# A change to a kernel

A Trainium2 kernel in Tile for eight cores. Each change is traced through the code before it is run; then its result is given, and at the end why.

## The inputs

From the reference program:

~~~python
kernel_name = 'mk_xattn_ffn_d1_seqx_r2_a7e938'
~~~

The reference program's inputs, by name, type and shape, before any split over the cores:

~~~text
x: bfloat16 [8, 1024, 512]
ctx_1024: bfloat16 [8, 64, 512]
L0_xattn_Wq: bfloat16 [512, 512]
L0_xattn_bq: bfloat16 [512]
L0_xattn_Wk: bfloat16 [512, 512]
L0_xattn_bk: bfloat16 [512]
L0_xattn_Wv: bfloat16 [512, 512]
L0_xattn_bv: bfloat16 [512]
L0_xattn_Wo: bfloat16 [512, 512]
L0_xattn_bo: bfloat16 [512]
L0_ffn_w_freq_real: bfloat16 [512, 512]
L0_ffn_w_freq_imag: bfloat16 [512, 512]
L0_ffn_bias: bfloat16 [512]
~~~

## The kernel

This version passes the check below.

~~~python
import ml_dtypes
import numpy as np
from concourse import bass, mybir
from concourse.libnrt import ArmIdentity, get_fabric
BF = mybir.dt.bfloat16
F32 = mybir.dt.float32
ET = mybir.EngineType
AF = mybir.ActivationFunctionType
OP = mybir.AluOpType
D = 512
ISQ = 1.0 / float(np.sqrt(32.0))
WS = ("Wq", "Wk", "Wv", "Wo")
PE_COL = 1.0 / 1950
R_LO, R_HI = 1e-30, 1e20
XN_ENG = {"DVE": 0.33}
def input_shard_spec():
    return {"L0_xattn_" + k: (("core_a", "core_b"), "hbm") for k in WS}
def rank0_of(arm):
    base = arm.logical - arm.logical % 8
    for k in range(128):
        a = ArmIdentity(k, n=128)
        if a.logical == base:
            return a.pa
def dft_tables():
    n = np.arange(D)
    ang = 2.0 * np.pi * (np.outer(n, n) % D) / D
    c, s = np.cos(ang), np.sin(ang)
    c1, s1 = c.copy(), s.copy()
    c1[0], s1[0] = 0.0, 0.0
    f1 = np.zeros((8, 128, 4, 192))
    for r in range(8):
        rows = np.array([t * 128 + 16 * r + i for t in range(4) for i in range(16)])
        blk = np.concatenate([c1[:, rows], s1[:, rows], -c1[:, rows]], axis=1)
        f1[r] = blk.reshape(4, 128, 192).transpose(1, 0, 2)
    f2 = np.concatenate([c[:, 0:257], s[:, 1:256]], axis=1).reshape(4, 128, D).transpose(1, 0, 2) / D
    return f1.astype(ml_dtypes.bfloat16), f2.astype(ml_dtypes.bfloat16)
class Op:
    def __init__(self, name, engs, fn, deps=(), prio=0.0, ready=0.0, alloc=None, uses=()):
        self.name, self.engs, self.fn, self.prio, self.ready = name, engs, fn, prio, ready
        self.deps, self.alloc, self.uses = list(deps), alloc, list(uses)
CHUNKS = [(0, 2), (2, 2), (4, 1), (5, 1), (6, 1), (7, 1)]
ORDER = """
    warm0 wWq wWk st0 wWqe:A wWv wWke:A st1 wWo rs00 warm1 wWve:D rs01 wWoe:D xn0 warm2 loads bW xn1 xT0 tWq st3 bq
    xT1 ctx xT1e:A xT0e:D tWk bqe ctxe0 st2 q01 ctxe1 rs1 q00 tWv qe01:D xn3 k xn2 qe00:A tWo xT3 ke0 xT2 ke1 v
    xT2e:D xT3e:A tW s02 ve1 s00 ex02 q11 ve0 ex00 s01 qe11:A s03 q10 ex03 ex01 s13 s12 qe10:A xb1 av1 A0 nm1 ex12
    s10 ex13 s11 A1 xb3 ex10 av0 ex11 st4 aT1 A2 xb5 aT1e:D A3 rs2 st5 wo1 Ae:A xn4 xb6 rs3 nm0 xT4 M xT4e:A xn5 xb2
    re1 xT5 av3 Me xT5e:A q20 rb1 xb7 x1T1 q31 nm3 aT0 q30 Mall qe31:D qe20:A aT3 x1T1e:D aT0e:A av2 qe30:D s20
    aT3e:A xc1 s32 nm2 s30 ex20 wo3 ex30 st7 ex32 aT2 q21 re3 aT2e:A xb0 f10 rs5 xc3 st6 qe21:A x1T3 xb4 rb3 wo2 xn7
    fi10 xT7 x1T3e:A re2 s22 xT7e:A av5 f30 xc2 rs4 nm5 rb2 q50 fi30 q51 ex22 xn6 aT5 qe50:D qe51:A x1T2 aT5e:D av4
    s50 x1T2e:A nm4 s52 ex50 wo5 ex52 aT4 re5 av7 aT4e:A f20 xc5 rb5 nm7 x1T5 wo4 fi20 x1T5e:A aT7 re4 f50 aT7e:A
    xc4 rb4 x1T4 fi50 wo7 x1T4e:D xT6 re7 f40 xT6e:A xc7 rb7 q40 fi40 q41 qe40:D x1T7 qe41:A wo0 x1T7e:D s40 re0 s42
    ex40 f70 xc0 ex42 x1T0 fi70 f7256 rb0 x1T0e:D av6 fi7256 f00 nm6 guard aT6 aT6e:A fi00 wo6 re6 xc6 x1T6 rb6
    x1T6e:D f6256 f60 fi6256 fi60
"""
def kernel(tc, ins, outs):
    nc = tc.nc
    out = outs[0]
    x = ins["x"]
    ctx = ins["ctx_1024"]
    fab = get_fabric()
    f1_np, f2_np = dft_tables()
    ident_d = nc.inline_tensor(np.eye(128).astype(ml_dtypes.bfloat16), name="ident_c")
    f1_d = nc.inline_tensor(f1_np.reshape(8, 128, 768), name="f1_c")
    f2_d = nc.inline_tensor(f2_np.reshape(128, 2048), name="f2_c")
    pid = nc.partition_id([ET.SP])
    with (
        tc.sbuf_pool(name="const", bufs=1) as cp,
        tc.sbuf_pool(name="work", bufs=4) as wp,
        tc.sbuf_pool(name="slow", bufs=1) as zp,
        tc.psum_pool(name="psm", bufs=6) as psm,
        tc.psum_pool(name="psa", bufs=1) as psa,
    ):
        ident = cp.tile([128, 128], BF, name="ident")
        wn = {k: cp.tile([128, 256], BF, name=f"n{k}") for k in WS}
        ws = {k: cp.tile([128, 2, 128], BF, name=f"s{k}") for k in WS}
        ctxn = cp.tile([64, D], BF, name="ctxn")
        xp = [cp.tile([128, 1, D], BF, name=f"x{j}") for j in range(2)]
        xp += [cp.tile([128, 2, D], BF, name=f"xp{c}") for c in range(1, 4)]
        xt = [xp[0][:, 0, :], xp[1][:, 0, :]] + [xp[2 + c][:, u, :] for c in range(3) for u in range(2)]
        wr = cp.tile([128, 4, D], BF, name="wr")
        wi = cp.tile([128, 4, D], BF, name="wi")
        f1 = cp.tile([128, 4, 192], BF, name="f1")
        f2 = cp.tile([128, 4, D], BF, name="f2")
        brow = {k: cp.tile([1, D], BF, name="b" + k) for k in ("bq",)}
        bbc = {k: cp.tile([128, D], BF, name="b" + k) for k in ("bv", "bo", "fb")}
        def wload(eng, k):
            eng.dma_start(out=wn[k][:], in_=ins["L0_xattn_" + k][:, :])
        def xload(eng, i):
            n = 1 if i < 2 else 2
            j = i if i < 2 else 2 * (i - 1)
            eng.dma_start(out=xp[i][:], in_=x[bass.ds(pid, 1), j * 128:(j + n) * 128, :].rearrange("a (c p) i -> p (a c) i", p=128))
        def row(nm):
            return ins[nm][:].rearrange("(a n) -> a n", a=1)
        nc.scalar.dma_start(out=ident[:], in_=ident_d[:, :])
        wload(nc.scalar, "Wq")
        wload(nc.scalar, "Wk")
        wload(nc.gpsimd, "Wv")
        wload(nc.gpsimd, "Wo")
        for k in ("bq",):
            nc.gpsimd.dma_start(out=brow[k][:], in_=row("L0_xattn_" + k))
        xload(nc.sync, 0)
        xload(nc.sync, 1)
        nc.sync.dma_start(out=ctxn[:], in_=ctx[bass.ds(pid, 1), :, :].rearrange("a k d -> k (a d)"))
        xload(nc.sync, 2)
        def late_loads(e):
            def load(out, in_):
                d = nc.sync.dma_start(out=out, in_=in_)
                for k in WS:
                    tc.add_manual_dep(d.ins, evac[k].ins.name,
                                      mybir.DependencyInfo(mybir.DependencyClass.Sync, mybir.DependencyReason.DATA),
                                      reason="the weights go first")
            def fl(t, name):
                load(t[:], ins[name][:, :].rearrange("(c p) i -> p c i", p=128))
            def xl(i):
                j = 2 * (i - 1)
                load(xp[i][:], x[bass.ds(pid, 1), j * 128:(j + 2) * 128, :].rearrange("a (c p) i -> p (a c) i", p=128))
            load(bbc["bv"][:], row("L0_xattn_bv").to_broadcast([128, D]))
            load(f1[:].rearrange("p a b -> p (a b)"), f1_d[bass.ds(pid, 1), :, :].rearrange("a p f -> p (a f)"))
            fl(wr, "L0_ffn_w_freq_real")
            fl(wi, "L0_ffn_w_freq_imag")
            load(bbc["bo"][:], row("L0_xattn_bo").to_broadcast([128, D]))
            load(f2[:].rearrange("p a b -> p (a b)"), f2_d[:, :])
            xl(3)
            load(bbc["fb"][:], row("L0_ffn_bias").to_broadcast([128, D]))
            xl(4)
        nc.scalar.preload_act_table_set("natural_log_exp_and_others")
        eps = cp.tile([128, 1], F32, name="eps")
        nc.gpsimd.memset(eps[:], 1e-5)
        ones = cp.tile([1, 128], BF, name="ones")
        nc.gpsimd.memset(ones[:], 1.0)
        junk = cp.tile([128, D], BF, name="junk")
        warm = cp.tile([128, D], BF, name="warm")
        nc.vector.memset(warm[:], 0.0)
        kbd = cp.tile([128, 4, 2, 128], BF, name="kbd")
        nc.vector.memset(kbd[:], 0.0)
        vbd = cp.tile([128, 8, 66], BF, name="vbd")
        nc.vector.memset(vbd[:], 0.0)
        nc.vector.memset(vbd[0:64, :, 32:33], 1.0)
        nc.vector.memset(vbd[64:128, :, 65:66], 1.0)
        Mall = cp.tile([128, 4, D], BF, name="Mall")
        mine = cp.tile([64, D], BF, name="mine")
        stage = [cp.tile([128, D], BF, name=f"st{j}") for j in range(8)]
        land = cp.tile([128, 7, 8, D], BF, name="land")
        xb = [cp.tile([128, D], BF, name=f"xb{j}") for j in range(8)]
        wT = {k: cp.tile([128, 4, 2, 2, 128], BF, name="t" + k) for k in WS}
        ctxT = cp.tile([128, 4, 2, 64], BF, name="ctxT")
        bqc = cp.tile([128, 4], F32, name="bqc")
        AT = cp.tile([128, 4, 128], BF, name="AT")
        ps, sb, evac = {}, {}, {}
        ops = []
        def new(pool, key, shape, dt):
            if pool == "psa":
                ps[key] = psa.tile(shape, dt, name="psa_t")
                return ps[key]
            n = int(np.prod(shape[1:]))
            ap = psm.tile([128, D], F32, name="psm_t")[:]
            if dt == BF:
                ap = ap.bitcast(BF)
            ap = ap[0:shape[0], 0:n]
            if len(shape) == 3:
                ap = ap.rearrange("p (a b) -> p a b", a=shape[1])
            ps[key] = ap
            return ap
        def add(name, engs, cost, fn, deps=(), prio=0.0, ready=0.0, alloc=None, uses=()):
            if isinstance(engs, str):
                engs = {engs: cost}
            if alloc:
                alloc = (alloc, name)
                uses = [name] + list(uses)
            ops.append(Op(name, engs, fn, deps, prio, ready, alloc, uses))
        def move(e, o, i):
            return nc.vector.tensor_copy(o, i) if e == "DVE" else nc.scalar.copy(o, i)
        EVB = {"DVE": 0.34, "ACT": 0.48}
        def transpose_op(name, rows, dst, deps, prio, ready=0.0, cols=128):
            def pe(e):
                t = new("psm", name, [128, 4, cols], BF)
                for i, r in enumerate(rows()):
                    nc.tensor.transpose(t[:, i, :], r, ident[0:cols, 0:cols])
            add(name, "PE", cols * 4 * PE_COL, pe, deps, prio, ready, alloc="psm")
            add(name + "e", EVB, 0, lambda e: move(e, dst(), ps[name][:]), [name], prio, uses=[name])
        def warm_pe(e, n=6):
            t = new("psm", "warm0", [128, D], F32) if n == 6 else ps["warm0"]
            for _ in range(n):
                nc.tensor.matmul(t, lhsT=warm[:, 0:128], rhs=warm[:], start=True, stop=True)
        add("warm0", "PE", 2.7, warm_pe, [], -20, 0.4, alloc="psm")
        add("warm1", "PE", 1.0, lambda e: warm_pe(e, 4), ["wWo"], -20, uses=["warm0"])
        add("warm2", "PE", 0.45, lambda e: warm_pe(e, 2), ["wWo"], -20, uses=["warm0"])
        for w, k in enumerate(WS):
            def w_pe(e, k=k):
                t = new("psm", "w" + k, [128, 2, 128], BF)
                for i in range(2):
                    nc.tensor.transpose(t[:, i, :], wn[k][:, i * 128:(i + 1) * 128], ident[:])
            add("w" + k, "PE", 0.22, w_pe, [], ready=(3.1, 3.3, 3.8, 4.4)[w], alloc="psm")
            add("w" + k + "e", {"DVE": .22, "ACT": .33}, 0,
                lambda e, k=k: evac.__setitem__(k, move(e, ws[k][:], ps["w" + k])), ["w" + k], uses=["w" + k])
        def w_bcast(e):
            with tc.collective(replica_groups=[list(range(8))], shared_outs=[wT[k][:] for k in WS], sems=4) as cc:
                incs = [cc.remote_dma_broadcast_einops(wT[k][:].rearrange("p a b t o -> p (a b) (t o)"),
                                                       ws[k][:].rearrange("p t o -> p (t o)"), remote_sem=cc.sems[n],
                                                       repeat="R p f -> S p R f") for n, k in enumerate(WS)]
                for n, k in enumerate(WS):
                    cc.wait_inc(cc.sems[n], incs[n], acquire=[wT[k][:]])
        add("bW", "POOL", 0.2, w_bcast, ["w" + k + "e" for k in WS])
        for n, k in enumerate(WS):
            add("t" + k, "DMA", 1.45 if n else 1.2, lambda e: None, ["t" + WS[n - 1] if n else "bW"])
        add("loads", "SP", 0.0, late_loads, ["w" + k + "e" for k in WS])
        add("tW", "POOL", 0.1, lambda e: None, ["tWo"])
        def ctx_pe(e):
            t = new("psm", "ctx", [128, 4, 64], BF)
            for i in range(4):
                nc.tensor.transpose(t[:, i, :], ctxn[:, i * 128:(i + 1) * 128], ident[0:64, 0:64])
        add("ctx", "PE", 0.22, ctx_pe, [], -8.4, 4.8, alloc="psm")
        add("ctxe0", {"ACT": .28}, 0, lambda e: move(e, ctxT[:, :, 0, :], ps["ctx"][:]), ["ctx"], -9, uses=["ctx"])
        add("ctxe1", {"ACT": .28}, 0, lambda e: move(e, ctxT[:, :, 1, :], ps["ctx"][:]), ["ctx"], -9, uses=["ctx"])
        def bq_pe(e):
            t = new("psm", "bq", [128, 4], F32)
            for i in range(4):
                nc.tensor.matmul(t[:, i:i + 1], lhsT=brow["bq"][:, i * 128:(i + 1) * 128], rhs=ones[:, 0:1],
                                 start=True, stop=True)
        add("bq", "PE", 0.18, bq_pe, [], -8.4, 4.8, alloc="psm")
        add("bqe", "DVE", 0.1, lambda e: nc.vector.tensor_copy(bqc[:], ps["bq"][:]), ["bq"], -9, uses=["bq"])
        def k_pe(e):
            t = new("psm", "k", [128, 4, 64], F32)
            for o in range(4):
                for i in range(4):
                    nc.tensor.matmul(t[:, o, :], lhsT=wT["Wk"][:, o, i // 2, i % 2, :], rhs=ctxT[:, i, 0, :],
                                     start=(i == 0), stop=(i == 3))
        def k_evac(hs):
            def fn(e):
                for h in hs:
                    dst = kbd[32 * h:32 * h + 32, :, h // 2, (h % 2) * 64:(h % 2) * 64 + 64]
                    src = ps["k"][32 * h:32 * h + 32, :, :]
                    if e == "ACT":
                        nc.scalar.mul(dst, src, ISQ)
                    else:
                        nc.vector.tensor_scalar(dst, src, ISQ, None, OP.mult)
            return fn
        add("k", "PE", 0.6, k_pe, ["ctxe0"] + ["tWk"], -7, alloc="psm")
        add("ke0", "DVE", 0.7, k_evac((0, 2)), ["k"], -7, uses=["k"])
        add("ke1", "ACT", 0.75, k_evac((1, 3)), ["k"], -7, uses=["k"])
        def v_pe(e):
            t = new("psm", "v", [128, D], F32)
            for i in range(4):
                nc.tensor.matmul(t[:], lhsT=ctxT[:, i, :, :].rearrange("p a k -> p (a k)"), rhs=wT["Wv"][:, :, i // 2, i % 2, :],
                                 start=(i == 0), stop=(i == 3))
        def v_evac(h):
            def half(t, p):
                return t[p].rearrange("p (u a d) -> p u a d", u=8, a=2)[:, :, h, :]
            p = slice(64 * h, 64 * h + 64)
            nc.vector.tensor_tensor(vbd[p, :, 33 * h:33 * h + 32], half(ps["v"], p), half(bbc["bv"], p), OP.add)
        add("v", "PE", 2048 * PE_COL, v_pe, ["ctxe0", "ctxe1"] + ["tWv"], 5, alloc="psm")
        for h in range(2):
            add(f"ve{h}", "DVE", 0.35, lambda e, h=h: v_evac(h), ["v"], 5, 11.5, uses=["v"])
        def spec1(k):
            def fn(e):
                if k == 0:
                    new("psm", "A0", [128, 4, 128], F32)
                for d in range(4):
                    nc.tensor.matmul(ps["A0"][:, k, :], lhsT=wr[:, d, k * 128:(k + 1) * 128], rhs=f1[:, d, 0:128],
                                     start=(d == 0), stop=False)
                for d in range(4):
                    nc.tensor.matmul(ps["A0"][:, k, :], lhsT=wi[:, d, k * 128:(k + 1) * 128], rhs=f1[:, d, 64:192],
                                     start=False, stop=(d == 3))
            return fn
        for k in range(4):
            add(f"A{k}", "PE", 1024 * PE_COL, spec1(k), [f"A{k - 1}"] if k else [], 6 + .1 * k, 15.1,
                alloc=None if k else "psm", uses=[] if not k else ["A0"])
        add("Ae", {"DVE": .6, "ACT": .48}, 0, lambda e: move(e, AT[:], ps["A0"][:]), ["A3"], 6, uses=["A0"])
        def spec2(e):
            t = new("psm", "M", [64, D], F32)
            for a, (lo, hi) in enumerate(((0, 257), (257, 512))):
                for k in range(4):
                    nc.tensor.matmul(t[:, lo:hi], lhsT=AT[:, k, a * 64:(a + 1) * 64], rhs=f2[:, k, lo:hi],
                                     start=(k == 0), stop=(k == 3))
        qs = cp.tile([64, 256], F32, name="qs")
        def spec_e(e):
            p = ps["M"]
            nc.vector.tensor_copy(qs[:, 0:255], p[:, 257:512])
            nc.vector.tensor_copy(mine[:, 0:257:256], p[:, 0:257:256])
            nc.vector.tensor_tensor(mine[:, 1:256], p[:, 1:256], qs[:, 0:255], OP.add)
            nc.vector.tensor_tensor(mine[:, 511:256:-1], p[:, 1:256], qs[:, 0:255], OP.subtract)
        def bcast(e):
            with tc.collective(replica_groups=[list(range(8))], shared_outs=[Mall[:]], sems=1) as cc:
                inc = cc.remote_dma_broadcast_einops(Mall[:], mine[:], remote_sem=cc.sems[0],
                                                     repeat="R (t i) c -> S (R i) t c",
                                                     sizes={"t": 4, "i": 16})
                cc.wait_inc(cc.sems[0], inc, acquire=[Mall[:]])
        add("M", "PE", 2048 * PE_COL, spec2, ["Ae"], 6, 16.9, alloc="psm")
        add("Me", "DVE", 1.12, spec_e, ["M"], 6, uses=["M"])
        add("Mall", "POOL", 3.2, bcast, ["Me"], 6)
        XREADY = (3.5, 4.3, 5.5, 5.5, 17.6, 17.6, 19.0, 19.0)
        T = 4.7
        CH = list(CHUNKS)
        chunk_of = {j0 + u: (c, u) for c, (j0, n) in enumerate(CH) for u in range(n)}
        def st1(e, c, u, j):
            st = wp.tile([128, 6], F32, name="st")
            nc.vector.bn_stats(st[:], xt[j])
            nc.vector.bn_aggr(sb["mv", c][:, u, :], st[:])
        def rs1(e, c, lo, hi):
            rs = sb["rs", c][:, lo:hi, :]
            nc.scalar.activation(rs, sb["mv", c][:, lo:hi, 1:2], AF.Ln, bias=eps[:])
            nc.scalar.activation(rs, rs, AF.Exp, scale=-0.5)
        def xn(e, c, u, j):
            sb["xn", j] = wp.tile([128, D], BF, name="xn")
            eng = nc.vector if e == "DVE" else nc.gpsimd
            eng.tensor_scalar(sb["xn", j][:], xt[j], sb["mv", c][:, u, 0:1], sb["rs", c][:, u, :],
                              OP.subtract, OP.mult)
        def xb_f(e, j):
            nc.gpsimd.tensor_tensor(xb[j][:], xt[j], bbc["bo"][:], OP.add)
        def q_pe(e, c, n, h):
            t = new("psm", f"q{c}{h}", [128, 2, n], F32)
            for a in range(2):
                o = 2 * h + a
                for i in range(4):
                    nc.tensor.matmul(t[:, a, :], lhsT=wT["Wq"][:, o, i // 2, i % 2, :],
                                     rhs=sb["xT", c][:, i, :], start=(i == 0), stop=(i == 3))
        def q_ev(e, c, n, h):
            t, d = ps[f"q{c}{h}"], sb["qT", c][:, 2 * h:2 * h + 2, :]
            if e == "DVE":
                nc.vector.tensor_tensor(d, t, bqc[:, 2 * h:2 * h + 2].unsqueeze(2).to_broadcast([128, 2, n]), OP.add)
            else:
                for a in range(2):
                    nc.scalar.activation(d[:, a, :], t[:, a, :], AF.Identity, bias=bqc[:, 2 * h + a:2 * h + a + 1])
        def s_pe(e, c, n, o, w):
            t = new("psm", f"s{c}{o}", [128, 2 * w, n], F32)
            for a in range(2 * w):
                nc.tensor.matmul(t[:, a, :], lhsT=kbd[:, o + a // 2, a % 2, :], rhs=sb["qT", c][:, o + a // 2, :],
                                 start=True, stop=True)
        def s_ex(e, c, o, w):
            nc.scalar.activation(sb["ex", c][:, 2 * o:2 * o + 2 * w, :], ps[f"s{c}{o}"], AF.Exp)
        for c, (j0, nt) in enumerate(CH):
            b, n = j0 * T, nt * 128
            bl, bq_ = (-7, -7.6) if c == 0 else (b, b)
            sb["mv", c] = cp.tile([128, nt, 2], F32, name=f"mv{c}")
            sb["rs", c] = cp.tile([128, nt, 1], F32, name=f"rs{c}")
            sb["xT", c] = cp.tile([128, 4, n], BF, name=f"xT{c}")
            sb["qT", c] = cp.tile([128, 4, n], BF, name=f"qT{c}")
            sb["ex", c] = cp.tile([128, 8, n], BF, name=f"ex{c}")
            for u in range(nt):
                j = j0 + u
                add(f"st{j}", "DVE", 0.8, lambda e, c=c, u=u, j=j: st1(e, c, u, j), ["xn1"] if j > 1 else [], bl - 3, XREADY[j])
                add(f"xn{j}", XN_ENG, 0, lambda e, c=c, u=u, j=j: xn(e, c, u, j), [f"rs{c}" + (str(u) if c == 0 else "")], bl - 2.5)
                add(f"xb{j}", "POOL", 1.35, lambda e, j=j: xb_f(e, j), [], b + 8, max(XREADY[j], 15.6))
                transpose_op(f"xT{j}",
                             lambda j=j: [sb["xn", j][:, i * 128:(i + 1) * 128] for i in range(4)],
                             lambda c=c, u=u: sb["xT", c][:, :, u * 128:u * 128 + 128], [f"xn{j}"], bl - 1.5)
            if c == 0:
                for u in range(2):
                    add(f"rs{c}{u}", "ACT", 0.43, lambda e, c=c, u=u: rs1(e, c, u, u + 1), [f"st{u}"])
            else:
                add(f"rs{c}", "ACT", 0.43, lambda e, c=c, nt=nt: rs1(e, c, 0, nt), [f"st{j0 + u}" for u in range(nt)])
            for h in range(2):
                add(f"q{c}{h}", "PE", 8 * n * PE_COL, lambda e, c=c, n=n, h=h: q_pe(e, c, n, h),
                    [f"xT{j0 + u}e" for u in range(nt)] + ["tWq"], bq_ + h, alloc="psm")
                add(f"qe{c}{h}", {"DVE": .06 + .27 * nt, "ACT": .4 + .16 * nt}, 0,
                    lambda e, c=c, n=n, h=h: q_ev(e, c, n, h), [f"q{c}{h}", "bqe"], bq_ + h, uses=[f"q{c}{h}"])
            w = 2 // nt
            for o in range(0, 4, w):
                add(f"s{c}{o}", "PE", 2 * w * n * PE_COL, lambda e, c=c, n=n, o=o, w=w: s_pe(e, c, n, o, w),
                    [f"qe{c}{o // 2}", "ke0", "ke1"], b + 1 + o * .5, alloc="psm")
                add(f"ex{c}{o}", "ACT", 0.48, lambda e, c=c, o=o, w=w: s_ex(e, c, o, w),
                    [f"s{c}{o}"], b + 1 + o * .5, uses=[f"s{c}{o}"])
        def av(e, j):
            t = new("psa", f"av{j}", [128, 2, 512], F32)
            c, o = chunk_of[j][0], chunk_of[j][1] * 128
            for u in range(8):
                nc.tensor.matmul(t[:, u // 4, (u % 4) * 66:(u % 4) * 66 + 66], lhsT=sb["ex", c][:, u, o:o + 128],
                                 rhs=vbd[:, u, :], start=True, stop=True)
        rcs = cp.tile([128, 8, 2, 8], F32, name="rcs")
        okl = cp.tile([128, 128], F32, name="okl")
        okh = cp.tile([128, 128], F32, name="okh")
        nok = cp.tile([128, 1], F32, name="nok")
        bad = cp.tile([128, 1], F32, name="bad")
        landb = cp.tile([128, 7], F32, name="landb")
        badb = cp.tile([128, 8], BF, name="badb")
        nc.gpsimd.memset(landb[:], 0.0)
        def norm(e, j):
            pv = ps[f"av{j}"][:, :, 0:264].rearrange("p a (h e) -> p a h e", e=33)
            rc = rcs[:, j, :, :].unsqueeze(3)
            nc.vector.reciprocal(rc, pv[:, :, :, 32:33])
            at = sb["at", j] = wp.tile([128, D], BF, name="at")
            nc.vector.tensor_tensor(at[:].rearrange("p (a h e) -> p a h e", a=2, h=8), pv[:, :, :, 0:32],
                                    rc.to_broadcast([128, 2, 8, 32]), OP.mult)
        def wo(e, j):
            t = new("psm", f"wo{j}", [128, D], F32)
            for i in range(4):
                nc.tensor.matmul(t[:], lhsT=sb["aT", j][:, i, :], rhs=wT["Wo"][:, :, i // 2, i % 2, :], start=(i == 0), stop=(i == 3))
        def resid(e, j):
            sb["x1", j] = wp.tile([128, D], BF, name="x1")
            sm = sb["sm", j] = wp.tile([128, 1], F32, name="sm")
            nc.vector.scalar_tensor_tensor(sb["x1", j][:], ps[f"wo{j}"][:], 1.0, xb[j][:], OP.mult, OP.add, accum_out=sm[:])
        def x1b(e, j):
            sb["x1b", j] = wp.tile([128, D], BF, name="x1b")
            nc.vector.tensor_tensor(sb["x1b", j][:], sb["x1", j][:], bbc["fb"][:], OP.add)
        def rs2(e, j):
            rs = sb["rs2", j] = wp.tile([128, 1], F32, name="rs2")
            em = wp.tile([128, 1], F32, name="em")
            sq = wp.tile([128, 1], F32, name="sq")
            nc.scalar.activation(em[:], sb["sm", j][:], AF.Square, scale=1.0 / D)
            nc.scalar.activation(em[:], em[:], AF.Identity, scale=-1.0, bias=eps[:])
            nc.scalar.activation(junk[:], sb["x1", j][:], AF.Square, accum_out=sq[:])
            nc.scalar.activation(rs[:], sq[:], AF.Ln, scale=1.0 / D, bias=em[:])
            nc.scalar.activation(rs[:], rs[:], AF.Exp, scale=-0.5)
        def tr_dst(nm, j):
            sb[nm, j] = wp.tile([128, 4, 128], BF, name=nm)
            return sb[nm, j][:]
        def parts(j):
            return [(0, 512)] if j < 6 else [(0, 256), (256, 512)]
        def ffn(e, j, lo, hi):
            t = new("psm", f"f{j}{lo}", [128, D], F32)
            for i in range(4):
                nc.tensor.matmul(t[:, lo:hi], lhsT=sb["x1T", j][:, i, :], rhs=Mall[:, i, lo:hi], start=(i == 0), stop=(i == 3))
        def final(e, j, lo, hi):
            nc.vector.scalar_tensor_tensor(stage[j][:, lo:hi], ps[f"f{j}{lo}"][:, lo:hi], sb["rs2", j][:],
                                           sb["x1b", j][:, lo:hi], OP.mult, OP.add)
        for j in range(8):
            b, c = j * T + 4, chunk_of[j][0]
            add(f"av{j}", "PE", 528 * PE_COL, lambda e, j=j: av(e, j), ["ve0", "ve1"] + [f"ex{c}{o}" for o in range(0, 4, 2 // CH[c][1])],
                b, alloc="psa")
            add(f"nm{j}", "DVE", 0.89, lambda e, j=j: norm(e, j), [f"av{j}"], b, uses=[f"av{j}"])
            transpose_op(f"aT{j}", lambda j=j: [sb["at", j][:, i * 128:(i + 1) * 128] for i in range(4)],
                         lambda j=j: tr_dst("aT", j), [f"nm{j}"], b + 1)
            add(f"wo{j}", "PE", 2048 * PE_COL, lambda e, j=j: wo(e, j), [f"aT{j}e"] + ["tWo"],
                b + 2, alloc="psm")
            add(f"re{j}", "DVE", 0.62, lambda e, j=j: resid(e, j), [f"wo{j}", f"xb{j}"], b + 2, uses=[f"wo{j}"])
            add(f"rb{j}", "ACT", 1.25, lambda e, j=j: rs2(e, j), [f"re{j}"], b + 3)
            add(f"xc{j}", "DVE", 0.34, lambda e, j=j: x1b(e, j), [f"re{j}"], b + 3.5)
            transpose_op(f"x1T{j}", lambda j=j: [sb["x1", j][:, i * 128:(i + 1) * 128] for i in range(4)],
                         lambda j=j: tr_dst("x1T", j), [f"re{j}"], b + 3)
            for lo, hi in parts(j):
                add(f"f{j}{lo}", "PE", 4 * (hi - lo) * PE_COL, lambda e, j=j, lo=lo, hi=hi: ffn(e, j, lo, hi),
                    [f"x1T{j}e", "Mall"], b + 4, alloc="psm")
                add(f"fi{j}{lo}", "DVE", 0.1 + 0.56 * (hi - lo) / 512, lambda e, j=j, lo=lo, hi=hi: final(e, j, lo, hi),
                    [f"f{j}{lo}", f"rb{j}", f"xc{j}"], b + 4, uses=[f"f{j}{lo}"])
        def guard(e):
            rv = rcs[:].rearrange("p j a h -> p (j a h)")
            nc.vector.tensor_scalar(okl[:], rv, R_LO, None, OP.is_ge)
            nc.vector.scalar_tensor_tensor(okh[:], rv, R_HI, okl[:], OP.is_le, OP.mult)
            nc.vector.tensor_reduce(nok[:], okh[:], mybir.AxisListType.X, OP.add)
            nc.vector.tensor_scalar(bad[:], nok[:], -1.0, 128.0, OP.mult, OP.add)
            nc.vector.tensor_copy(badb[:, 7:8], bad[:])
        add("guard", "DVE", 1.2, guard, [f"nm{j}" for j in range(8)], 7 * T + 7.2)
        steps = {o.name: o for o in ops}
        done = set()
        with tc.manual_schedule(engines={ET.PE, ET.DVE, ET.Activation, ET.Pool}):
            for tok in ORDER.split():
                n, _, e = tok.partition(":")
                o = steps[n]
                assert done.issuperset(o.deps), n
                o.fn({"D": "DVE", "A": "ACT", "": next(iter(o.engs))}[e])
                done.add(n)
        assert len(done) == len(ops)
        last = [n for n in ORDER.split() if n[:2] == "fi" or n == "guard"]
        pieces = [(int(n[2]), int(n[3:]), hi) for n in last if n != "guard" for lo, hi in parts(int(n[2])) if lo == int(n[3:])]
        flag_at = min(last.index("guard") + 1, len(pieces))
        with tc.collective(replica_groups=[list(range(8))], shared_outs=[land[:], landb[:]], sems=len(pieces) + 1) as cc:
            sems = cc.sems
            for arm in tc.SwitchCoreId(engines=[ET.Pool], n=128):
                r = arm.logical % 8
                d = rank0_of(arm)
                if r != 0:
                    m = fab.get_dma_mask(arm.pa.rid, int(arm.pa.se_id), d.rid, int(d.se_id))
                    for n, (j, lo, hi) in enumerate(pieces + [(None, 0, 0)]):
                        if n == flag_at:
                            cc.remote_dma(landb[:, r - 1:r], bad[:], remote_sem=sems[-1],
                                          pid=d.pnc, routing_id=d.rid, dma_engine_mask=m)
                        if j is None:
                            break
                        cc.remote_dma(land[:, r - 1, j, lo:hi], stage[j][:, lo:hi], remote_sem=sems[n],
                                      pid=d.pnc, routing_id=d.rid, dma_engine_mask=m)
                else:
                    cc.wait_entry_barrier(synchronizes=[land[:], landb[:]])
                    for n, (j, lo, hi) in enumerate(pieces + [(None, 0, 0)]):
                        if n == flag_at:
                            cc.wait_inc(sems[-1], 80, acquire=[landb[:]])
                        if j is None:
                            break
                        cc.wait_inc(sems[n], 80, acquire=[land[:, :, j, lo:hi]])
        for arm in tc.SwitchCoreId(engines=[ET.SP], n=128):
            if arm.logical % 8 == 0:
                for j, lo, hi in pieces:
                    nc.sync.dma_start(out=out[0, j * 128:(j + 1) * 128, lo:hi], in_=stage[j][:, lo:hi])
                    nc.sync.dma_start(out=out[1:8, j * 128:(j + 1) * 128, lo:hi].rearrange("b p d -> p b d"),
                                      in_=land[:, :, j, lo:hi])
        onec = cp.tile([128, 1], BF, name="onec")
        nc.gpsimd.memset(onec[:], 1.0)
        nc.vector.tensor_copy(badb[:, 0:7], landb[:])
        pf = psm.tile([128, D], F32, name="psm_t")
        nc.tensor.matmul(pf[0:1, 0:8], lhsT=onec[:], rhs=badb[:], start=True, stop=True)
        cnt = cp.tile([1, 1], F32, name="cnt")
        flag = cp.tile([1, 1], mybir.dt.int32, name="flag")
        nc.vector.tensor_reduce(cnt[:], pf[0:1, 0:8], mybir.AxisListType.X, OP.add)
        nc.vector.tensor_scalar(flag[:], cnt[:], 0.0, None, OP.is_gt)
        unsafe = nc.values_load(flag[0:1, 0:1], engines=[ET.SP, ET.PE, ET.DVE, ET.Activation, ET.Pool], min_val=0, max_val=1)
        with tc.If(unsafe > 0):
            with tc.For_i(0, 8, 1) as bi:
                nc.sync.dma_start(out=ctxn[:], in_=ctx[bass.ds(bi, 1), :, :].rearrange("a k d -> k (a d)"))
                ctx_pe("")
                for a in range(2):
                    nc.vector.tensor_copy(ctxT[:, :, a, :], ps["ctx"])
                k_pe("")
                k_evac((0, 1, 2, 3))("DVE")
                v_pe("")
                v_evac(0)
                v_evac(1)
                with tc.For_i(0, 1024, 128) as ti:
                    xz = xp[0][:, 0, :]
                    nc.sync.dma_start(out=xz, in_=x[bass.ds(bi, 1), bass.ds(ti, 128), :].rearrange("a p i -> p (a i)"))
                    xt[0] = xz
                    CH[0] = (0, 1)
                    for k in ("xT", "qT", "ex"):
                        sb[k, 0] = sb[k, 5]
                    st1("DVE", 0, 0, 0)
                    st1("DVE", 0, 1, 0)
                    rs1("ACT", 0, 0, 2)
                    xn("DVE", 0, 0, 0)
                    xb_f("POOL", 0)
                    def flip(dst, src):
                        t = new("psm", "flip", [128, 4, 128], BF)
                        for i in range(4):
                            nc.tensor.transpose(t[:, i, :], src[:, i * 128:(i + 1) * 128], ident[:])
                        nc.vector.tensor_copy(dst, t)
                    flip(sb["xT", 0][:], sb["xn", 0][:])
                    for h in range(2):
                        q_pe("", 0, 128, h)
                        q_ev("ACT", 0, 128, h)
                    sc = psa.tile([128, 2, 512], F32, name="psa_t")
                    for o in range(4):
                        nc.tensor.matmul(sc[:, o // 2, (o % 2) * 256:(o % 2) * 256 + 256], lhsT=sb["qT", 0][:, o, :],
                                         rhs=kbd[:, o, :, :].rearrange("p a k -> p (a k)"), start=True, stop=True)
                    mx = zp.tile([128, 16], F32, name="mx")
                    sh = wr[:].rearrange("p a b -> p (a b)").bitcast(F32).rearrange("p (h k) -> p h k", k=64)
                    pz = wi[:].rearrange("p a b -> p (a b)")[:, 0:1024]
                    sv = sc[:].rearrange("p a (h k) -> p (a h) k", k=64)
                    nc.vector.tensor_reduce(mx[:], sv, mybir.AxisListType.X, OP.max)
                    nc.vector.tensor_tensor(sh, sv, mx[:].unsqueeze(2).to_broadcast([128, 16, 64]), OP.subtract)
                    nc.scalar.activation(pz, sh.rearrange("p h k -> p (h k)"), AF.Exp)
                    for g in range(2):
                        flip(sb["ex", 0][:, 4 * g:4 * g + 4, :], pz[:, g * 512:(g + 1) * 512])
                    av("", 0)
                    norm("", 0)
                    sb["aT", 0] = wp.tile([128, 4, 128], BF, name="aT")
                    flip(sb["aT", 0][:], sb["at", 0][:])
                    wo("", 0)
                    resid("", 0)
                    rs2("", 0)
                    x1b("", 0)
                    sb["x1T", 0] = wp.tile([128, 4, 128], BF, name="x1T")
                    flip(sb["x1T", 0][:], sb["x1", 0][:])
                    ffn("", 0, 0, 512)
                    oz = stage[0] = xp[1][:, 0, :]
                    final("", 0, 0, 512)
                    nc.sync.dma_start(out=out[bass.ds(bi, 1), bass.ds(ti, 128), :].rearrange("a p i -> p (a i)"), in_=oz)
~~~

## The check

Each version is built for the chip and then run in the instruction-level simulator with its race detector on. The run must end, and the outputs must be finite and agree with the reference within bounds. A version can fail by a data race, a semaphore race, a deadlock, NaN or inf, wrong values, a read of memory that it has not written, or a refusal by the build. The simulator fills memory that was never written with NaN and refuses most reads of bytes that still belong to an earlier tile. Tile gives a tile its slot at its first write; tiles of one tag take their slots in the order in which the code first writes them, while other ready work may be reordered; a deadlock over slots is found when the kernel is built.

## Change 1, to the kernel above

~~~diff
--- before.py
+++ after.py
@@ -38,19 +38,19 @@
     def __init__(self, name, engs, fn, deps=(), prio=0.0, ready=0.0, alloc=None, uses=()):
         self.name, self.engs, self.fn, self.prio, self.ready = name, engs, fn, prio, ready
         self.deps, self.alloc, self.uses = list(deps), alloc, list(uses)
-CHUNKS = [(0, 2), (2, 2), (4, 1), (5, 1), (6, 1), (7, 1)]
+CHUNKS = [(0, 1), (1, 1), (2, 2), (4, 1), (5, 1), (6, 1), (7, 1)]
 ORDER = """
-    warm0 wWq wWk st0 wWqe:A wWv wWke:A st1 wWo rs00 warm1 wWve:D rs01 wWoe:D xn0 warm2 loads bW xn1 xT0 tWq st3 bq
-    xT1 ctx xT1e:A xT0e:D tWk bqe ctxe0 st2 q01 ctxe1 rs1 q00 tWv qe01:D xn3 k xn2 qe00:A tWo xT3 ke0 xT2 ke1 v
-    xT2e:D xT3e:A tW s02 ve1 s00 ex02 q11 ve0 ex00 s01 qe11:A s03 q10 ex03 ex01 s13 s12 qe10:A xb1 av1 A0 nm1 ex12
-    s10 ex13 s11 A1 xb3 ex10 av0 ex11 st4 aT1 A2 xb5 aT1e:D A3 rs2 st5 wo1 Ae:A xn4 xb6 rs3 nm0 xT4 M xT4e:A xn5 xb2
-    re1 xT5 av3 Me xT5e:A q20 rb1 xb7 x1T1 q31 nm3 aT0 q30 Mall qe31:D qe20:A aT3 x1T1e:D aT0e:A av2 qe30:D s20
-    aT3e:A xc1 s32 nm2 s30 ex20 wo3 ex30 st7 ex32 aT2 q21 re3 aT2e:A xb0 f10 rs5 xc3 st6 qe21:A x1T3 xb4 rb3 wo2 xn7
-    fi10 xT7 x1T3e:A re2 s22 xT7e:A av5 f30 xc2 rs4 nm5 rb2 q50 fi30 q51 ex22 xn6 aT5 qe50:D qe51:A x1T2 aT5e:D av4
-    s50 x1T2e:A nm4 s52 ex50 wo5 ex52 aT4 re5 av7 aT4e:A f20 xc5 rb5 nm7 x1T5 wo4 fi20 x1T5e:A aT7 re4 f50 aT7e:A
-    xc4 rb4 x1T4 fi50 wo7 x1T4e:D xT6 re7 f40 xT6e:A xc7 rb7 q40 fi40 q41 qe40:D x1T7 qe41:A wo0 x1T7e:D s40 re0 s42
-    ex40 f70 xc0 ex42 x1T0 fi70 f7256 rb0 x1T0e:D av6 fi7256 f00 nm6 guard aT6 aT6e:A fi00 wo6 re6 xc6 x1T6 rb6
-    x1T6e:D f6256 f60 fi6256 fi60
+    warm0 wWk st0 wWq wWke:A wWqe:A wWv wWo warm1 wWve:D rs0 st1 wWoe:A xn0 bq bqe bW tWq tWk tWv ctx xT0 rs1 xn1
+    st2 ctxe0 xT0e:A xT1 xT1e:D loads st3 ctxe1 q01 qe01:D rs2 q00 q11 q10 qe00:A k ke1 xn3 xT3 xT3e:A xn2 qe11:D
+    qe10:D xT2 ke0 xb1 v s10 s00 ve1 xb2 s02 xT2e:A q20 ex00 s12 ve0 ex02 av0 nm0 q21 ex10 qe20:A s21 s20 qe21:D tWo
+    ex12 ex21 ex20 xb4 av1 A0 A1 s23 aT0 aT0e:A nm1 aT1 aT1e:A A2 st4 A3 s22 tW Ae:A st5 wo1 st6 xb5 rs3 xn4 rs4
+    ex23 M xT4 ex22 re1 rb1 x1T1 xn5 xb0 Me st7 xT5 xT4e:A xT5e:A wo0 rs5 x1T1e:A re0 av2 nm2 q31 qe31:D xn6 q30
+    qe30:A xc0 q41 qe41:A q40 qe40:D av3 s32 ex32 xc1 aT2 rs6 aT2e:D s30 nm3 Mall ex30 f10 fi10 x1T0 s42 av4 nm4 s40
+    wo2 xT6 rb0 x1T0e:D re2 ex42 aT4 aT4e:D ex40 xn7 f00 xT6e:A fi00 rb2 q50 xc2 av5 x1T2 q51 nm5 wo4 re4 xc4 qe50:A
+    s50 aT5 x1T2e:A qe51:A ex50 s52 ex52 f20 fi20 xT7 aT5e:A av6 x1T4 wo5 xT7e:A x1T4e:A xb6 nm6 f40 re5 aT6 xc5 rb4
+    fi40 aT6e:D rb5 q60 qe60:D aT3 q61 x1T5 x1T5e:A wo6 f50 qe61:A re6 aT3e:A x1T6 s62 xc6 ex62 xb7 fi50 s60 wo3
+    ex60 rb6 x1T6e:D xb3 re3 av7 nm7 f60 fi60 x1T3 f6256 fi6256 x1T3e:A aT7 aT7e:D xc3 f30 rb3 fi30 wo7 re7 xc7 rb7
+    x1T7+11 x1T7e:D f70+7 guard fi70 f7256 fi7256
 """
 def kernel(tc, ins, outs):
     nc = tc.nc
@@ -146,7 +146,7 @@
         ctxT = cp.tile([128, 4, 2, 64], BF, name="ctxT")
         bqc = cp.tile([128, 4], F32, name="bqc")
         AT = cp.tile([128, 4, 128], BF, name="AT")
-        ps, sb, evac = {}, {}, {}
+        ps, sb, evac, pad = {}, {}, {}, {}
         ops = []
         def new(pool, key, shape, dt):
             if pool == "psa":
@@ -154,6 +154,8 @@
                 return ps[key]
             n = int(np.prod(shape[1:]))
             ap = psm.tile([128, D], F32, name="psm_t")[:]
+            for _ in range(pad.get(key, 0)):
+                nc.tensor.matmul(ap[:, 0:128], lhsT=warm[:, 0:128], rhs=warm[:, 0:128], start=True, stop=True)
             if dt == BF:
                 ap = ap.bitcast(BF)
             ap = ap[0:shape[0], 0:n]
@@ -176,21 +178,20 @@
                 t = new("psm", name, [128, 4, cols], BF)
                 for i, r in enumerate(rows()):
                     nc.tensor.transpose(t[:, i, :], r, ident[0:cols, 0:cols])
-            add(name, "PE", cols * 4 * PE_COL, pe, deps, prio, ready, alloc="psm")
+            add(name, "PE", cols * 4 * PE_COL, pe, list(deps) + (["warm1"] if name == "xT0" else []), prio, ready, alloc="psm")
             add(name + "e", EVB, 0, lambda e: move(e, dst(), ps[name][:]), [name], prio, uses=[name])
         def warm_pe(e, n=6):
             t = new("psm", "warm0", [128, D], F32) if n == 6 else ps["warm0"]
             for _ in range(n):
                 nc.tensor.matmul(t, lhsT=warm[:, 0:128], rhs=warm[:], start=True, stop=True)
         add("warm0", "PE", 2.7, warm_pe, [], -20, 0.4, alloc="psm")
-        add("warm1", "PE", 1.0, lambda e: warm_pe(e, 4), ["wWo"], -20, uses=["warm0"])
-        add("warm2", "PE", 0.45, lambda e: warm_pe(e, 2), ["wWo"], -20, uses=["warm0"])
+        add("warm1", "PE", 1.0, lambda e: warm_pe(e, 4), ["wWo", "warm0"], -20, uses=["warm0"])
         for w, k in enumerate(WS):
             def w_pe(e, k=k):
                 t = new("psm", "w" + k, [128, 2, 128], BF)
                 for i in range(2):
                     nc.tensor.transpose(t[:, i, :], wn[k][:, i * 128:(i + 1) * 128], ident[:])
-            add("w" + k, "PE", 0.22, w_pe, [], ready=(3.1, 3.3, 3.8, 4.4)[w], alloc="psm")
+            add("w" + k, "PE", 0.22, w_pe, ["warm0"], ready=(3.1, 3.3, 3.8, 4.4)[w], alloc="psm")
             add("w" + k + "e", {"DVE": .22, "ACT": .33}, 0,
                 lambda e, k=k: evac.__setitem__(k, move(e, ws[k][:], ps["w" + k])), ["w" + k], uses=["w" + k])
         def w_bcast(e):
@@ -339,16 +340,12 @@
             for u in range(nt):
                 j = j0 + u
                 add(f"st{j}", "DVE", 0.8, lambda e, c=c, u=u, j=j: st1(e, c, u, j), ["xn1"] if j > 1 else [], bl - 3, XREADY[j])
-                add(f"xn{j}", XN_ENG, 0, lambda e, c=c, u=u, j=j: xn(e, c, u, j), [f"rs{c}" + (str(u) if c == 0 else "")], bl - 2.5)
+                add(f"xn{j}", XN_ENG, 0, lambda e, c=c, u=u, j=j: xn(e, c, u, j), [f"rs{c}"], bl - 2.5)
                 add(f"xb{j}", "POOL", 1.35, lambda e, j=j: xb_f(e, j), [], b + 8, max(XREADY[j], 15.6))
                 transpose_op(f"xT{j}",
                              lambda j=j: [sb["xn", j][:, i * 128:(i + 1) * 128] for i in range(4)],
                              lambda c=c, u=u: sb["xT", c][:, :, u * 128:u * 128 + 128], [f"xn{j}"], bl - 1.5)
-            if c == 0:
-                for u in range(2):
-                    add(f"rs{c}{u}", "ACT", 0.43, lambda e, c=c, u=u: rs1(e, c, u, u + 1), [f"st{u}"])
-            else:
-                add(f"rs{c}", "ACT", 0.43, lambda e, c=c, nt=nt: rs1(e, c, 0, nt), [f"st{j0 + u}" for u in range(nt)])
+            add(f"rs{c}", "ACT", 0.43, lambda e, c=c, nt=nt: rs1(e, c, 0, nt), [f"st{j0 + u}" for u in range(nt)])
             for h in range(2):
                 add(f"q{c}{h}", "PE", 8 * n * PE_COL, lambda e, c=c, n=n, h=h: q_pe(e, c, n, h),
                     [f"xT{j0 + u}e" for u in range(nt)] + ["tWq"], bq_ + h, alloc="psm")
@@ -444,13 +441,15 @@
         done = set()
         with tc.manual_schedule(engines={ET.PE, ET.DVE, ET.Activation, ET.Pool}):
             for tok in ORDER.split():
-                n, _, e = tok.partition(":")
+                n, _, k = tok.partition("+")
+                n, _, e = n.partition(":")
+                pad[n] = int(k or 0)
                 o = steps[n]
                 assert done.issuperset(o.deps), n
                 o.fn({"D": "DVE", "A": "ACT", "": next(iter(o.engs))}[e])
                 done.add(n)
         assert len(done) == len(ops)
-        last = [n for n in ORDER.split() if n[:2] == "fi" or n == "guard"]
+        last = [n.partition("+")[0] for n in ORDER.split() if n[:2] == "fi" or n == "guard"]
         pieces = [(int(n[2]), int(n[3:]), hi) for n in last if n != "guard" for lo, hi in parts(int(n[2])) if lo == int(n[3:])]
         flag_at = min(last.index("guard") + 1, len(pieces))
         with tc.collective(replica_groups=[list(range(8))], shared_outs=[land[:], landb[:]], sems=len(pieces) + 1) as cc:
@@ -509,10 +508,10 @@
                     xt[0] = xz
                     CH[0] = (0, 1)
                     for k in ("xT", "qT", "ex"):
-                        sb[k, 0] = sb[k, 5]
+                        sb[k, 0] = sb[k, 6]
                     st1("DVE", 0, 0, 0)
-                    st1("DVE", 0, 1, 0)
-                    rs1("ACT", 0, 0, 2)
+                    st1("DVE", 0, 0, 0)
+                    rs1("ACT", 0, 0, 1)
                     xn("DVE", 0, 0, 0)
                     xb_f("POOL", 0)
                     def flip(dst, src):
~~~

### Trace

1. Hunks in order.
- `CHUNKS`: chunk (0,2) splits into (0,1) and (1,1), so there are seven chunks; shapes of `mv`, `rs`, `xT`, `qT`, `ex` and all chunk-indexed op names shift.
- `ORDER`: rewritten; this sets first-write order in `psm` (6 slots), `psa` (1 slot) and the `wp` tags (4 slots each).
- `pad` dict, and pad matmuls in `new` into fp32 columns 0:128 of a fresh `psm_t`.
- `xT0` gains the dep `warm1`; `warm2` is removed; `w*` gain the dep `warm0`.
- `xn{j}` depends on `rs{c}`; the split `rs00/rs01` is removed.
- Token parser for `+k`; `last` strips it.
- Slow path: `sb[k, 6]`, `st1` twice on u=0, `rs1(…, 0, 1)`.

2. Chunk map. j0→c0, j1→c1, j2 and j3→c2, j4→c3, j5→c4, j6→c5, j7→c6. Chunk 2 has w=1 and needs s20..s23; the others have w=2 and need s{c}0 and s{c}2. `q_pe` fills [128,2,128] or [128,2,256], and `s_pe` fills 4×128 or 2×256 fp32, each at most one bank. Names such as `rs2` and `s20` stay unique.

3. Does `assert done.issuperset(o.deps)` hold?
- Start: warm0 precedes every w*; warm1 follows wWo; xT0 follows warm1; bW and loads follow wWoe; st2 and st3 follow xn1; rs2 follows st3.
- Scores: s10 and s00 follow ke0, ke1, qe10, qe00; s02 follows qe01; s12 follows qe11; s21 and s20 follow qe20; s23 and s22 follow qe21; s32/qe31, s30/qe30, s42/qe41, s40/qe40, s50/qe50, s52/qe51, s62/qe61, s60/qe60 are each in order.
- av0 follows ex00, ex02, ve0, ve1; av1 follows ex12; av2 and av3 follow ex22; av4 follows ex30; av5 follows ex40; av6 follows ex52; av7 follows ex60.
- re0/xb0, re3/xb3, re5/xb5, re6/xb6, re7/xb7 are in order; f10 follows Mall; guard follows nm7; fi60 follows rb6 and xc6; fi40 follows rb4.
Every op appears once, so the count assert holds too.

4. `loads` moves later. Are bias tiles read before their load is traced? `bbc["bv"]` is first read in ve1, `bbc["bo"]` in xb1, `wr`/`f1` in A0, xt[4] in xb4, xt[5..7] in st5, st6 and st7. All these tokens come after `loads`. `evac[k]` is filled for all four weights by wWoe:A.

5. `psa`, one slot. The sequence is av0 nm0, av1 nm1, av2 nm2, av3 nm3, av4 nm4, av5 nm5, av6 nm6, av7 nm7. Each av{j} is traced after the nm that releases the slot before it.

6. `psm`, six slots, live count in trace order.
- warm0, wWk, wWq give 3; two evacuations, wWv, wWo, warm1 end the first group; wWoe leaves 0. bq/bqe; ctx, xT0, xT1 peak 2 to 3; ctxe1 leaves 0.
- q00, q11, q10 (3), qe00, k (3), xT3 in and out, qe11, qe10, xT2, ke0 leaves xT2. Then v, s10, s00, s02 give 5; xT2e 4; q20 5; ex00 4; s12 5; ve0, ex02 3; q21 4; ex10, qe20 2; s21, s20 4; down to 0 at ex20.
- A0, s23, aT0 peak 3; s22, Ae, wo1 give s23, s22, wo1; ex23; M, xT4 4; ex22, re1 2; x1T1 3; Me; xT5; wo0; 0 at re0.
- s32, aT2, s30, f10 peak 2; x1T0, s42, s40, wo2, xT6 give 5, all released by ex40.
- q50, x1T2, q51, wo4 4; s50, aT5 4; later x1T4, wo5, xT7 3; f40, aT6; aT3, q61, x1T5, wo6, f50 peak 4; x1T6, f50, s62, s60, wo3 peak 3 to 4; the tail peaks at 2.
The peak is 5, so a slot released by earlier-traced work is always available.

7. `wp` tags: the fifth tile of a tag needs an earlier one released.
- `xn`: order 0,1,3,2,4,5,6,7; each xT{j} follows closely.
- `at`: at3 lives from nm3 to aT3. at4, at5, at6 are each read by aT4, aT5, aT6 before the next norm; at most 2 live.
- `aT`: aT0 lives to wo0 beside aT1; later aT5, aT6, aT3 are each freed by their wo; at most 2.
- `x1` (readers rb, xc, x1T): x1_1 ends at xc1, x1_0 at rb0, x1_2 at x1T2, x1_4 at rb4, x1_5 at x1T5, x1_6 at rb6, x1_3 at rb3; at most 2 live.
- `x1b`, `rs2`, `x1T`: each ends at its fi or f; x1b5 with x1b6, and x1b4 with x1b5, are the overlaps.
- `sm` ends at rb{j}, alongside `x1`.
No slot cycle forms.

8. Pad before `x1T7` (11 matmuls). `pad[n]` is set before `o.fn`, and the key passed to `new` is the op name `x1T7`. The operands are bf16 `warm`, set by `nc.vector.memset(warm[:], 0.0)`; the output is fp32 [128,128] = bytes 0..511 of the bank, a legal PSUM write with `start=True, stop=True`. Could the zeros survive or be added to? The four transposes then write bf16 [128,4,128] = bytes 0..1023. The Trainium skill, page "PSUM — Partial Sum Buffer", states that matmuls start and complete in program order, and that a 2-byte transpose never accumulates but overwrites. All use the full array, so no row tiles differ. x1T7e reads bytes 0..1023, all rewritten. The PE neighbour before is wo7, in another live tile or in a released one.

9. Pad before `f70` (7 matmuls). The key is `f"f{j}{lo}"` = `f70`. The real group writes columns 0:256 with `start=(i == 0)`, which clears the bank's written-bits and overwrites the zeros at i=0; i=1..3 add. fi70 reads 0:256 only. In the slow path the keys are `flip`, `f00`, `ctx`, `k`, `v`, `q00`, `q01`, `wo0`, all with pad 0.

10. Removed `warm2`: its two matmuls had no reader. The `warm0` tile is released after warm1, and xT0 is traced after it.

11. `pieces`. `last` is fi10 fi00 fi20 fi40 fi50 fi60 fi6256 fi30 guard fi70 fi7256: ten pieces, as before, with 11 semaphores. `flag_at` = min(8+1, 10) = 9; before it was min(7+1, 10) = 8. Senders and core 0 use the same index, so the flag goes between (7,0,256) and (7,256,512) on both sides. Each piece keeps its own semaphore and the wait of 80. The pieces cover all 8×512 columns.

12. Slow path. `sb["mv",0]` is now [128,1,2], and u=0 with `rs1(…,0,1)` stays inside it; the doubled `st1` rewrites the same bytes. `sb[k,6]` has n=128, matching `q_pe("",0,128,h)` and `chunk_of[0]` = (0,0). The shapes build.

13. Weighing. The asserts hold, pool peaks stay within their slot counts, and the moved reads follow their writers. The riskiest new access is the fp32 pad followed by bf16 transposes in the `x1T7` bank; it is closed by `nc.tensor.transpose(t[:, i, :], …)` rewriting bytes 0..1023 in PE order, and for `f70` by `start=(i == 0)`. The forecast is a pass.

Verdict before the run: it passes the check (chance of passing: 82 in 100).

### Result

The version passed the check.

## Why change 1 passed

A near version read memory that it had not written, or went out of bounds:

~~~text
concourse.bass_interp.WorkerFailure: Worker process crashed during simulation: 1 (exit code 1), 2 (exit code 1), 3 (exit code 1), 4 (exit code 1), 5 (exit code 1), 6 (exit code 1), 8 (exit code 1)
Worker 1 raised RuntimeError: Attempt to read data for sbuf tensor bbo_133 (id: 27) accessed memory that's uninitialized
(The other workers' errors are in this exception's `raised`, and on stderr.)
~~~

From that version to this one:

~~~diff
--- before.py
+++ after.py
@@ -41,15 +41,15 @@
 CHUNKS = [(0, 1), (1, 1), (2, 2), (4, 1), (5, 1), (6, 1), (7, 1)]
 ORDER = """
-    warm0 wWq st0 wWk wWke:A wWqe:A wWv wWve:D rs0 wWo wWoe:A bW tWq warm1 st1 rs1 xn0 xT0 xT0e:A ctx ctxe0 xn1 st2
-    bq xT1 q01 bqe ctxe1 xb0 q00 st3 xT1e:A rs2 q11 tWk k q10 xb5 qe01:A xn3 xT3 xn2 xT2 ke0 qe10:D tWv xT2e:D
-    qe00:A xb1 v ve1 qe11:A ke1 xT3e:A s02 ex02 s00 ex00 tWo s10 q21 xb7 ve0 av0 nm0 s12 q20 qe20:D aT0 A0 ex12 ex10
-    av1 tW qe21:A aT0e:A s23 ex23 s21 ex21 s20 s22 nm1 ex22 ex20 st4 rs3 A1 A2 A3 Ae:A st5 av2 wo0 xn4 aT1 M nm2 re0
-    rs4 xT4 aT1e:A aT2 xn5 Me xT4e:A aT2e:A st7 rs6 st6 xT5 xT5e:A wo1 re1 x1T0 x1T0e:A q31 wo2 q30 xc0 qe31:D rb1
-    xb2 rb0 re2 xn7 qe30:A x1T1 x1T1e:D s32 ex32 q41 av3 nm3 Mall loads q40 rs5 f00 qe41:D s30 ex30 aT3 s42 ex42
-    qe40:D s40 x1T2 av4 xb3 rb2 fi00 f10 aT3e:D xc1 ex40 xc2 nm4 wo3 x1T2e:D aT4 fi10 aT4e:A re3 xb4 av5 f20 xn6
-    x1T3 x1T3e:A xT6 xT6e:A rb3 wo4 fi20 xT7 xT7e:A f30 nm5 aT5 aT5e:A xc3 q51 q50 qe51:A re4 wo5 rb4 s52 fi30 ex52
-    xc4 qe50:D s50 ex50 q60 x1T4 x1T4e:A re5 x1T5 xc5 x1T5e:D qe60:A rb5 q61 qe61:D av6 nm6 f40 fi40 s62 ex62 s60
-    aT6 f50 fi50 xb6 ex60 av7 nm7 aT6e:A wo6 re6 aT7+5 aT7e:D xc6 x1T6 x1T6e:D wo7 rb6 f60 re7 f6256 x1T7 fi60
-    fi6256 x1T7e:D f70+9 xc7 f7256 rb7 fi70 fi7256 guard
+    warm0 wWk st0 wWq wWke:A wWqe:A wWv wWo warm1 wWve:D rs0 st1 wWoe:A xn0 bq bqe bW tWq tWk tWv ctx xT0 rs1 xn1
+    st2 ctxe0 xT0e:A xT1 xT1e:D loads st3 ctxe1 q01 qe01:D rs2 q00 q11 q10 qe00:A k ke1 xn3 xT3 xT3e:A xn2 qe11:D
+    qe10:D xT2 ke0 xb1 v s10 s00 ve1 xb2 s02 xT2e:A q20 ex00 s12 ve0 ex02 av0 nm0 q21 ex10 qe20:A s21 s20 qe21:D tWo
+    ex12 ex21 ex20 xb4 av1 A0 A1 s23 aT0 aT0e:A nm1 aT1 aT1e:A A2 st4 A3 s22 tW Ae:A st5 wo1 st6 xb5 rs3 xn4 rs4
+    ex23 M xT4 ex22 re1 rb1 x1T1 xn5 xb0 Me st7 xT5 xT4e:A xT5e:A wo0 rs5 x1T1e:A re0 av2 nm2 q31 qe31:D xn6 q30
+    qe30:A xc0 q41 qe41:A q40 qe40:D av3 s32 ex32 xc1 aT2 rs6 aT2e:D s30 nm3 Mall ex30 f10 fi10 x1T0 s42 av4 nm4 s40
+    wo2 xT6 rb0 x1T0e:D re2 ex42 aT4 aT4e:D ex40 xn7 f00 xT6e:A fi00 rb2 q50 xc2 av5 x1T2 q51 nm5 wo4 re4 xc4 qe50:A
+    s50 aT5 x1T2e:A qe51:A ex50 s52 ex52 f20 fi20 xT7 aT5e:A av6 x1T4 wo5 xT7e:A x1T4e:A xb6 nm6 f40 re5 aT6 xc5 rb4
+    fi40 aT6e:D rb5 q60 qe60:D aT3 q61 x1T5 x1T5e:A wo6 f50 qe61:A re6 aT3e:A x1T6 s62 xc6 ex62 xb7 fi50 s60 wo3
+    ex60 rb6 x1T6e:D xb3 re3 av7 nm7 f60 fi60 x1T3 f6256 fi6256 x1T3e:A aT7 aT7e:D xc3 f30 rb3 fi30 wo7 re7 xc7 rb7
+    x1T7+11 x1T7e:D f70+7 guard fi70 f7256 fi7256
 """
 def kernel(tc, ins, outs):
~~~

The exposed place is the position of `loads` in `ORDER`. Outside the slow path, which reuses `wr` and `wi` as scratch, `late_loads` holds the only writes of `bbc["bo"]`, `bbc["bv"]`, `wr`, `wi`, `f1`, `f2`, `bbc["fb"]`, `xp[3]` and `xp[4]`. The readers do not list `loads` as a dependency: `xb{j}` is added with deps `[]`, so `assert done.issuperset(o.deps)` cannot catch a misplaced token. Tile draws its dependencies from the order in which accesses are traced, so a read traced before the DMA gets no wait on it. The deciding rule comes from the code: `loads` must precede every reader of those tiles in `ORDER`.

In the near version `loads` stands after `Mall`, while `xb0` stands early, right after `ctxe1`. `xb_f` runs `nc.gpsimd.tensor_tensor(xb[j][:], xt[j], bbc["bo"][:], OP.add)` on a tile that nothing has written. The message names `bbo_133` as uninitialized, which matches the name `"b" + k` for `bo`. The message names no instruction; the reader is likely `xb0`, the first `xb` token there. `xb5`, `xb1`, `ve1`, `A0` and `st4` are misplaced the same way.

In this version the order is `xT1e:D loads st3`. The first readers all follow: `xb1` for `bo`, `ve1` for `bv`, `A0` for `wr`, `wi`, `f1`, `xb4` for `xp[3]`, `M` for `f2`, `xc0` for `fb`, `st6` for `xp[4]`. Each read therefore waits on its load.

The trace in hindsight. Step 4 decided it: every reader of a late-loaded tile follows `loads`. Several items are false. In step 6: "x1T6, f50, s62, s60, wo3 peak 3 to 4"; the recount gives a peak of 3 there (f50, x1T6, s62, then x1T6, s60, wo3). Step 6 has three more: "ctx, xT0, xT1 peak 2 to 3" is a peak of 2, since `xT0e` precedes `xT1`; "s32, aT2, s30, f10 peak 2" is a peak of 1, since each is read out before the next is written; and "all released by ex40" misses `xT6`, which lives until `xT6e`. Step 7 names two `x1b` overlaps as the only ones, but x1b0 also overlaps x1b1 (`xc1` precedes `fi00`) and x1b2 overlaps x1b4 (`xc4` precedes `fi20`); at most 2 are live. The overall `psm` peak of 5 against 6 slots stands. The result settles that no slot deadlock forms at build and that the pad matmuls before `x1T7` and `f70` leave correct values in the simulator; the chip was not run. Step 12 covers the slow path, and the result does not show whether it executed.

To carry over. When a hand-written issue order is rearranged, find each step that is the sole writer of a tile but is absent from its readers' declared dependencies, and check that its token precedes the first reader of every tile it fills.
